# A change to a kernel

A Trainium2 kernel in raw Bass. Each change is traced through the code before it is run; then its result is given, and at the end why.

## The inputs

The reference program's inputs, by name, type and shape:

~~~text
x: float32 [16, 256, 256]
ctx_1024: float32 [16, 256, 256]
g_xattn: float32 [1]
g_ffn: float32 [1]
L0_xattn_W_kv: float32 [512, 256]
L0_xattn_b_kv: float32 [512]
L0_xattn_W_out: float32 [256, 256]
L0_xattn_b_out: float32 [256]
L0_ffn_gate_w: float32 [8, 256]
L0_ffn_w1: float32 [8, 256, 1024]
L0_ffn_w2: float32 [8, 1024, 256]
~~~

## The kernel

This version passes the check below. Parts that the changes do not touch are left out, as marked.

~~~python
from contextlib import ExitStack
import concourse.bass as bass
from concourse import mybir
def flamingo_gated_block_kernel(nc, x, ctx_in, g_xattn, g_ffn, W_kv, b_kv, W_out, b_out, gate_w, w1, w2, out):
    fp32 = mybir.dt.float32
    bf16 = mybir.dt.bfloat16
    f32r = mybir.dt.float32r
    u32 = mybir.dt.uint32
    ALU = mybir.AluOpType
    ACT = mybir.ActivationFunctionType
    AX = mybir.AxisListType
    B, T, D = x.shape
    E, _, F = w1.shape
    P = 128
    H = 16
    DK = D // H
    CAP = 2 * T // E
    G = 4
    BG = B // G
    J = T // P
    TG = BG * J
    DC = D // P
    FC = F // P
    PR = BG // 2
    START, EARLY, LATE, FIRST_ROUTING, ROUTING = (11, 11), (12, 11), (12, 13), (4, 13), (4, 13)
    HR = 8
    HV, HP = max(LATE), H - min(ROUTING)
    EPS = 1e-5
    Q = 4
    FQ = F // Q
    NT = G * TG
    NE = G * E
    LAG = 3
    XB = 6
    N0 = E + LAG
    R0 = BG * E
# ... lines 37 to 42 stand in the diff
    plain = [u for u in range(NT) if u not in AHEAD]
    order = {u: j for j, u in enumerate(plain)}
    routing = lambda s: s % TG == 2 and s > TG
    with_x = lambda t: t < N0 - 2 or routing(t + 1)
    x2_steps = lambda t: 3 * t - sum(with_x(u) for u in range(t))
    heads = lambda t: (START if t == 0 else FIRST_ROUTING if t == N0 - 1 else EARLY if t < N0 - 1 else
                       ROUTING if routing(t) else LATE)
    Sc_count = lambda t: t + 1 + min(t, N0 - 2)
    quarters = lambda s: [divmod(i, Q) for i in range(3 * s + min(s, 2), 3 * s + 3 + min(s + 1, 2))] if s < N0 - 1 else []
    assert 2 * CAP == P and TG == E and BG == 4 and n1 == NE - E - 2
# ... lines 53 to 56 left out
    w1_q = w1.rearrange("e (c p) (q f) -> e q p c f", p=P, q=Q)
    w2_d = w2.rearrange("e (f p) d -> e p f d", p=P)
    w1x_d = nc.dram_tensor("w1_parts", [E * Q, P, 2, DC, FQ], fp32).ap()
    xn_d = [nc.dram_tensor(f"xn_scratch{g}", [TG * P, D], fp32).ap() for g in range(G)]
    es = ExitStack()
    with es:
        def sb(name, shape, dt=fp32):
            return es.enter_context(nc.sbuf_tensor(name, shape, dt))
        def sb_overlaid(first, second):
            with nc.sbuf_tensor(*first) as one:
                pass
            return one, sb(*second)
        def sem(name):
            return es.enter_context(nc.semaphore(name))
        def sems(name, k):
            return [sem(f"{name}{i}") for i in range(k)]
# ... lines 73 to 78 left out
        row_base = sb("row_base", [P, 2, PR])
        wkvT = sb("wkvT", [P, DC, 2 * D])
        woT = sb("woT", [P, DC, D])
        gwT = sb("gwT", [P, DC, E])
        bias_b = sb("bias_b", [3, 3 * D], bf16)
        xt = sb("xt", [P, XB, D])
        ct = sb("ct", [P, 2, D])
        ctT = sb("ctT", [P, DC, P])
# ... lines 87 to 93 stand in the diff
        tree_b = sb("tree_b", [P, HP * DK * 4])
        tree_c = sb("tree_c", [P, HP * DK * 2])
        S = sb("S", [P, H * DK])
        Sc = sb("Sc", [P, H * DK])
        Ex = sb("Ex", [P, H * DK])
        den = sb("den", [P, H])
        co = sb("co", [P, D])
        con = sb("con", [P, D])
        coT = sb("coT", [P, DC, P])
# ... lines 103 to 118 left out
        xnT = sb("xnT", [P, DC, P])
# ... lines 120 to 134 left out
        ids = sb("ids", [P, 2, PR * E], u32)
        gts = sb("gts", [P, 2, PR * E])
        xg = sb("xg", [P, 2, PR, D])
        xin = sb("xin", [P, 2, 2, DC, BG * CAP], f32r)
        hl, hT = sb_overlaid(("hl", [P, 2, FC, BG * CAP], f32r), ("hT", [P, 2, FC, BG * CAP], fp32))
        bias_pc = hT[0:1].rearrange("o a f n -> o (a f n)").bitcast(bf16)[:, 0:9 * D].rearrange("o (k n) -> o k n", k=3)
# ... lines 141 to 159 stand in the diff
        out_bias_scaled = sem("out_bias_scaled")
        setup_t, wkvT_ready, rest_ready = sem("setup_t"), sem("wkvT_ready"), sem("rest_ready")
        bias_rows, bias_step, bias_moved = sem("bias_rows"), sem("bias_step"), sem("bias_moved")
        grec_ready, eps_ready, ve_set, shift_ready = sem("grec_ready"), sem("eps_ready"), sem("ve_set"), sem("shift_ready")
        shift2_ready = sem("shift2_ready")
        x_loaded, c_loaded = sems("x_loaded", XB), sems("c_loaded", 2)
        ca_loaded, caT_psum, caT_ready, kva_psum, kva_ready = (
            sem("ca_loaded"), sem("caT_psum"), sem("caT_ready"), sem("kva_psum"), sem("kva_ready"))
        ctT_psum, ctT_ready, kv_psum, kvs_ready = sem("ctT_psum"), sem("ctT_ready"), sem("kv_psum"), sem("kvs_ready")
        x_step, vex_ready, x2_step, ve_ready, rs_ready = (
            sem("x_step"), sem("vex_ready"), sem("x2_step"), sem("ve_ready"), sem("rs_ready"))
        q_ready, xn_ready = sem("q_ready"), sem("xn_ready")
        prodv_s, prodp_s, tree_s = sem("prodv_s"), sem("prodp_s"), sem("tree_s")
        prods_ready, sums_psum = sem("prods_ready"), sem("sums_psum")
        Sv_done, Sp_done, mx_done, Sc_ready, E_ready, den_done, rden_done = (
            sem("Sv_done"), sem("Sp_done"), sem("mx_done"), sem("Sc_ready"), sem("E_ready"), sem("den_done"), sem("rden_done"))
        cov_done, cop_done, con_ready = sem("cov_done"), sem("cop_done"), sem("con_ready")
        coT_psum, coT_ready, wo_psum, x2_ready = sem("coT_psum"), sem("coT_ready"), sem("wo_psum"), sem("x2_ready")
        x2_stored, xn_stored = sems("x2_stored", 2), sems("xn_stored", 2)
        xnT_psum, xnT_ready, lg_psum, lg_ready = sem("xnT_psum"), sem("xnT_ready"), sem("lg_psum"), sem("lg_ready")
        gstep, gexp_ready, pr_ready, prT_psum, work_ready, found8, round_done, lists_ready = (
            sem("gstep"), sem("gexp_ready"), sem("pr_ready"), sem("prT_psum"), sem("work_ready"), sem("found8"),
            sem("round_done"), sem("lists_ready"))
        route_psum, ids_ready, gts_ready = sem("route_psum"), sem("ids_ready"), sem("gts_ready")
        index_cast, late_moved, earlier_set, gap_made, gap_kept = (
            sem("index_cast"), sem("late_moved"), sem("earlier_set"), sem("gap_made"), sem("gap_kept"))
# ... lines 186 to 195 stand in the diff
        @block.sync
        def _(sp):
            def load_x(t):
                if t >= XB:
                    sp.wait_ge(x2_ready, t - XB + 1)
                sp.dma_start(xt[:, t % XB, :], x_t[t]).then_inc(x_loaded[t % XB], 16)
            def load_c(t):
                if t in AHEAD:
                    return
                j = order[t]
                if j >= 2:
                    sp.wait_ge(ctT_psum, j - 1)
                sp.dma_start(ct[:, j % 2, :], c_t[t]).then_inc(c_loaded[j % 2], 16)
            def store_x2(t):
                sp.wait_ge(x2_ready, t + 1)
                sp.dma_start(o_t[t], x2[:, t % 2, :]).then_inc(x2_stored[t % 2], 16)
            def store_xn(t):
                sp.wait_ge(xn_ready, t + 1)
                sp.dma_start(xn_d[t // TG][P * (t % TG):P * (t % TG) + P, :], xn[:, t % 2, :]).then_inc(xn_stored[t % 2], 16)
# ... lines 215 to 221 stand in the diff
                sp.dma_start(w1raw[:, e % 2, k], w1_q[e, k]).then_inc(raw_loaded[e % 2][k], 16)
# ... lines 223 to 232 stand in the diff
            load_c(0)
            sp.dma_start(gates[:, 0:1], g_xattn.rearrange("(a n) -> a n", a=1).broadcast_to([P, 1])).then_inc(gates_loaded, 16)
            sp.dma_start(gates[:, 1:2], g_ffn.rearrange("(a n) -> a n", a=1).broadcast_to([P, 1])).then_inc(gates_loaded, 16)
            for a in range(DC):
                sp.dma_start(worow[:, a, :], W_out[P * a:P * (a + 1), :]).then_inc(rest_loaded, 16)
            sp.dma_start(gwrow[:, :], gate_w).then_inc(rest_loaded, 16)
            load_x(1)
            load_c(1)
            sp.wait_ge(bias_step, 10)
            for k in range(3):
                sp.dma_start(bias_b[k:k + 1, :], bias_pc[0:1, k, :]).then_inc(bias_moved, 16)
# ... lines 244 to 246 left out
            for e in range(2):
                for k in range(Q):
                    load_raw(e, k)
            for s in range(NT):
# ... lines 251 to 253 left out
                if s == 6:
                    for i, u in enumerate(AHEAD):
                        sp.dma_start(ca[:, i, :], c_t[u]).then_inc(ca_loaded, 16)
                if s == 5 or s == 7:
                    load_w2((s - 5) // 2)
                if s == N0 - 1:
                    for k in range(Q):
                        sp.wait_ge(parts_stored[k], 16 * E)
                        load_w1(0, k)
                if 0 <= n and n + 1 < NE:
                    for k in range(2):
                        load_w1(n + 1, k)
# ... lines 266 to 277 left out
                if 0 <= n and n + 1 < NE:
                    for k in range(2, Q):
                        load_w1(n + 1, k)
                if 0 < s <= NT:
                    store_x2(s - 1)
                if 1 <= n and n + 1 < NE:
                    load_w2(n + 1)
            for k in range(2):
                load_w1(n1, k)
            store_xn(NT - 2)
            store_x2(NT - 1)
            load_w1(n1, 2)
# ... lines 290 to 299 stand in the diff
                sp.wait_ge(done, 16 * NE)
        @block.gpsimd
        def _(pool):
            def share(heads, in0, in1, dst, n_tree, done, root=None):
                full = [P, heads, DK, DK]
                in0, in1 = in0.unsqueeze(1).broadcast_to(full), in1.unsqueeze(2).broadcast_to(full)
                pv = prod_p[:, 0:heads * DK * DK].rearrange("p (h a b) -> p h a b", a=DK, b=DK)
                pool.tensor_tensor(pv, in0, in1, ALU.mult).then_inc(prodp_s, 1)
# ... lines 308 to 310 left out
                src = prod_p[:, 0:heads * DK * DK].rearrange("p (r b) -> p r b", b=DK)
                for k, buf in enumerate((tree_a, tree_b, tree_c)):
                    w = DK >> (k + 1)
                    nxt = buf[:, 0:heads * DK * w].rearrange("p (r b) -> p r b", b=w)
                    pool.tensor_tensor(nxt, src[:, :, 0:w], src[:, :, w:2 * w], ALU.add).then_inc(tree_s, 1)
                    pool.wait_ge(tree_s, 3 * n_tree + k + 1)
                    src = nxt
                pool.tensor_tensor(dst.rearrange("p (r b) -> p r b", b=1), src[:, :, 0:1], src[:, :, 1:2], ALU.add).then_inc(done, 1)
# ... lines 319 to 328 left out
            def kv_rows(t):
                return kva[:, AHEAD.index(t), :] if t in AHEAD else kvs[:, t % 2, :]
            def scores(t):
# ... lines 332 to 335 left out
                pool.wait_ge(kvs_ready, t + 1)
# ... lines 337 to 339 left out
            def values(t):
                hc = heads(t)[1]
                Vv = kv_rows(t)[:, D:2 * D].rearrange("p (d t) -> p d t", t=DK)
                Ev = Ex[:, :].rearrange("p (h t) -> p h t", t=DK)[:, hc:H, :]
                pool.wait_ge(E_ready, t + 1)
                if t > 0:
# ... lines 346 to 353 stand in the diff
                if n >= 2:
                    pool.wait_ge(xt_psum, n - 1)
                for p in range(PR):
                    pool.indirect_dma_start(out=xg[:, n % 2, p, :], out_offset=None, in_=xn_d[g][:, :],
# ... lines 358 to 365 stand in the diff
                    pool.wait_ge(y_ready, 2 * n + p + 1)
                    if n > 0:
                        pool.wait_ge(added[p], 16 * n)
                    pool.indirect_dma_start(out=out_rows[:, :],
                                            out_offset=bass.IndirectOffsetOnAxis(ap=ids[:, g % 2, p * E + e:p * E + e + 1], axis=0),
                                            in_=ys[:, n % 2, p, :], in_offset=None, element_offset=g * TG * P * D,
                                            compute_op=ALU.add).then_inc(added[p], 16)
            def rows_in(s):
                m = s - E - 1
                if m >= 0 and m % E != 0 and m < NE:
                    gather(m)
            def first_rows_in(s):
                m = s - E - 2
                if m >= 0 and m % E == 0 and m < NE:
                    gather(m)
            def rows_out(s):
                if 0 <= s - N0 - 2 < NE:
# ... lines 383 to 389 left out
            pool.tensor_scalar(minus_ident[:, :], ident[:, :], -1.0, None, ALU.mult).then_inc(minus_ready, 1)
            for beta in range(2):
                for p in range(PR):
                    ins = pool.memset(row_base[:, beta, p:p + 1], float(T * (2 * p + beta)))
            ins.then_inc(base_ready, 1)
# ... lines 395 to 411 left out
            gather(n1 + 1)
            rsqrt(NT + 3)
            add_rows(n1 - 3)
            add_rows(n1 - 2)
            gather(n1 + 2)
            gather(n1 + 3)
            add_rows(n1 - 1)
            add_rows(n1)
            for n in range(n1 + 4, NE):
                gather(n)
                add_rows(n - 3)
            for n in range(NE - 3, NE):
                add_rows(n)
        @block.vector
        def _(dve):
            def wait_apart(sem, value):
                dve.wait_ge(sem, value)
                dve.memset(spare[:, :], 0.0)
            def products(heads, in0, in1, dst, n, done):
# ... lines 431 to 433 left out
                dve.tensor_tensor(pv, in0, in1, ALU.mult).then_inc(prodv_s, 1)
                dve.wait_ge(prodv_s, n + 1)
                dve.tensor_reduce(dst, prod_v[:, 0:heads * DK * DK].rearrange("p (r b) -> p r b", b=DK), axis=AX.X, op=ALU.add).then_inc(done, 1)
            def summed_products(t, half):
# ... lines 438 to 447 left out
                else:
                    dve.wait_ge(kvs_ready, t + 1)
                dve.tensor_tensor(pv, Kp, qi, ALU.mult).then_inc(prods_ready, 1)
            def residual(t):
# ... lines 452 to 454 left out
                dve.tensor_tensor(x2[:, t % 2, :], S0[:, 0:D], xt[:, t % XB, :], ALU.add).then_inc(x2_ready, 1)
            def tile(t):
# ... lines 457 to 464 left out
                dve.wait_ge(kvs_ready, t + 1)
# ... lines 466 to 482 left out
                if summed(t):
                    dve.wait_ge(mx_done, Sc_count(t) - 1)
                    dve.tensor_tensor(Sd[:, 0:HR], Sm, sum_max[:, :].unsqueeze(2).broadcast_to([P, HR, DK]),
                                      ALU.subtract).then_inc(Sc_ready, 1)
                dve.wait_ge(mx_done, Sc_count(t))
                dve.tensor_tensor(Sd[:, h0:H], Sv[:, h0:H], row_max[:, h0:H].unsqueeze(2).broadcast_to([P, H - h0, DK]),
                                  ALU.subtract).then_inc(Sc_ready, 1)
# ... lines 490 to 496 left out
                dve.tensor_reduce(den[:, :], Ev, axis=AX.X, op=ALU.add).then_inc(den_done, 1)
                products(hc, Vp, Ev[:, 0:hc, :], co[:, 0:hc * DK], 2 * t + 1, cov_done)
                if 0 <= t - N0 + 1:
                    low_tokens(t - N0 + 1)
# ... lines 501 to 505 left out
                dve.wait_ge(cop_done, t + 1)
# ... lines 507 to 509 left out
                dve.tensor_tensor(con[:, :].rearrange("p (h d) -> p h d", d=DK), co[:, :].rearrange("p (h d) -> p h d", d=DK),
                                  row_rec.unsqueeze(2).broadcast_to([P, H, DK]), ALU.mult).then_inc(con_ready, 1)
# ... lines 512 to 514 left out
            def gate_start(g):
# ... lines 516 to 518 left out
                dve.tensor_tensor(v8(lgs), v8(lg), bc(gmx), ALU.subtract).then_inc(gstep, 1)
            def gate_probs(g):
# ... lines 521 to 525 left out
                dve.tensor_tensor(v8(pr), v8(pe_), bc(grec), ALU.mult).then_inc(pr_ready, 1)
# ... lines 527 to 530 left out
            def top_rounds(g, rounds):
                for r in rounds:
                    n = g * (CAP // 8) + r
                    eight = slice(8 * r, 8 * r + 8)
# ... lines 535 to 542 left out
            def lists_out(g):
# ... lines 544 to 548 left out
                dve.tensor_scalar(late_f[:, :], top_f[R0:R2, :], float(P), None, ALU.add).then_inc(late_moved, 1)
# ... lines 550 to 552 left out
                dve.tensor_tensor(id_gap[:, :], top_f[0:R0, :], backward(late_f), ALU.subtract).then_inc(gap_made, 1)
# ... lines 554 to 556 left out
                dve.tensor_tensor(id_gap[:, :], id_gap[:, :], earlier[:, :], ALU.mult).then_inc(gap_kept, 1)
                dve.wait_ge(gap_kept, g + 1)
                dve.tensor_tensor(lists2[:, 0], twice(id_gap[:, :]), twice(backward(late_f)), ALU.add).then_inc(lists_ready, 1)
# ... lines 560 to 563 left out
            def routes(g):
# ... lines 565 to 567 left out
                        dve.wait_ge(done, 16 * E * (g - 1))
                lists = XT[:, T:T + 2 * R0].rearrange("q (v p b e) -> q v p b e", v=2, b=2, e=E)
                for beta in range(2):
                    rows = slice(CAP * beta, CAP * (beta + 1))
                    dve.tensor_tensor(ids[rows, g % 2, :].rearrange("q (p e) -> q p e", e=E), lists[rows, 0, :, beta, :],
                                      row_base[rows, beta, :].unsqueeze(2).broadcast_to([CAP, PR, E]), ALU.add).then_inc(ids_ready, 1)
            def low_tokens(n):
# ... lines 575 to 602 stand in the diff
                src = row[0:1, 0:D].rearrange("o (t d two) -> o two t d", d=DK, two=2)
                hk = H // 2
                dve.tensor_copy(bias_row[0:1, D // 2 * half:D // 2 * (half + 1)].rearrange("o (t d) -> o t d", d=DK), src[:, 0])
                dve.tensor_copy(bias_row[0:1, D:2 * D].rearrange("o (d t) -> o t d", t=H)[:, hk * half:hk * (half + 1), :], src[:, 1]).then_inc(bias_rows, 1)
            def take_wkvT(c):
                dve.wait_ge(setup_t, c + 1)
                src = bank[4 + 2 * c]
# ... lines 610 to 613 left out
            for i, cols in enumerate((slice(0, 2 * D), slice(2 * D, 3 * D))):
                if i == 1:
                    for c in range(DC):
                        take_wkvT(c)
                    dve.wait_ge(out_bias_scaled, 1)
                for k in range(3):
                    dve.tensor_copy(bias_pc[0:1, k, cols], bias_row[0:1, cols]).then_inc(bias_step, 1)
                    dve.wait_ge(bias_step, 5 * i + 2 * k + 1)
                    if k < 2:
                        dve.tensor_tensor(bias_row[0:1, cols], bias_row[0:1, cols], bias_pc[0:1, k, cols], ALU.subtract).then_inc(bias_step, 1)
# ... lines 624 to 629 left out
            residual(NT - 1)
            low_tokens(n1)
            gate_start(gl)
            gate_probs(gl)
            take_probs(gl)
            top_rounds(gl, range(CAP // 16))
            low_tokens(n1 + 1)
# ... lines 637 to 643 stand in the diff
            def copy(dst, src, done):
                act.activation(dst, src, ACT.Copy).then_inc(done, 1)
            def take_caT(i):
                act.wait_ge(caT_psum, i + 1)
                if i >= 2:
                    act.wait_ge(kva_psum, i - 1)
                copy(caT[:, i % 2, :], YB[:, 0:D], caT_ready)
            def take_kva(i):
                act.wait_ge(kva_psum, i + 1)
                copy(kva[:, i, :], HB[i % 2][:, :], kva_ready)
            def take_ctT(t):
                if t in AHEAD:
# ... lines 656 to 658 left out
            def take_kv(t):
                if t in AHEAD:
                    act.wait_ge(kva_ready, NA)
                    act.wait_ge(con_ready, t - 1)
                    copy(KV[t % 2][:, :], kva[:, AHEAD.index(t), :], kvs_ready)
# ... lines 664 to 667 left out
                if t >= 2:
                    act.wait_ge(cop_done, t - 1)
                copy(kvs[:, t % 2, :], KV[t % 2][:, :], kvs_ready)
            def exponentials(t):
                act.wait_ge(Sc_ready, Sc_count(t))
                if t > 0:
                    act.wait_ge(cov_done, t)
                    act.wait_ge(cop_done, t)
                act.activation(Ex[:, :], Sc[:, :], ACT.Exp, scale=DK ** -0.5).then_inc(E_ready, 1)
# ... lines 677 to 679 left out
            def x_stats(t):
                act.wait_ge(x_loaded[t % XB], 16 * (t // XB) + 16)
                act.activation(x_junk[:, :], xt[:, t % XB, :], ACT.Copy, accum_out=x_sum[:, :]).then_inc(x_step, 1)
                act.wait_ge(x_step, 3 * t + 1)
                act.activation(x_mean[:, t % 4:t % 4 + 1], x_sum[:, :], ACT.Copy, scale=-1.0 / D).then_inc(x_step, 1)
# ... lines 685 to 690 left out
                act.activation(ve[:, 0:1], x_square[:, :], ACT.Identity, bias=eps[:, :], scale=1.0 / D).then_inc(vex_ready, 1)
            def x2_stats(t):
                if with_x(t):
# ... lines 694 to 696 left out
                    act.activation(x2[:, t % 2, :], S0[:, 0:D], ACT.Copy, accum_out=x2_sum[:, :]).then_inc(x2_ready, 1)
                    act.wait_ge(x2_ready, t + 1)
                else:
                    act.wait_ge(x2_ready, t + 1)
                    act.activation(x_junk[:, :], x2[:, t % 2, :], ACT.Copy, accum_out=x2_sum[:, :]).then_inc(x2_step, 1)
                    act.wait_ge(x2_step, x2_steps(t + 1) - 2)
                act.activation(x2_mean[:, t % 2:t % 2 + 1], x2_sum[:, :], ACT.Copy, scale=-1.0 / D).then_inc(x2_step, 1)
# ... lines 704 to 708 left out
                act.activation(ve[:, 1:2], x2_square[:, :], ACT.Identity, bias=eps[:, :], scale=1.0 / D).then_inc(ve_ready, 1)
            def make_q(t):
                act.wait_ge(rs_ready, t + 1)
                act.activation(x_shift[:, :], x_mean[:, t % 4:t % 4 + 1], ACT.Copy, scale=rs[:, t % 2, 0:1]).then_inc(shift_ready, 1)
# ... lines 713 to 716 left out
                act.activation(q[:, t % 2, :], xt[:, t % XB, :], ACT.Identity, bias=x_shift[:, :], scale=rs[:, t % 2, 0:1]).then_inc(q_ready, 1)
            def make_xn(t):
                act.wait_ge(rs_ready, t + 5)
                act.activation(x2_shift[:, :], x2_mean[:, t % 2:t % 2 + 1], ACT.Copy, scale=rs[:, t % 2, 1:2]).then_inc(shift2_ready, 1)
# ... lines 721 to 724 left out
                act.activation(xn[:, t % 2, :], x2[:, t % 2, :], ACT.Identity, bias=x2_shift[:, :], scale=rs[:, t % 2, 1:2]).then_inc(xn_ready, 1)
# ... lines 726 to 736 left out
            def take_probs(g):
# ... lines 738 to 740 left out
                copy(work[:, :], XT[0:R2, 0:P], work_ready)
            def take_gates(g):
                act.wait_ge(ids_ready, 2 * (g + 1))
                lists = XT[:, T:T + 2 * R0].rearrange("q (v p b e) -> q v p b e", v=2, b=2, e=E)
                for beta in range(2):
                    rows = slice(CAP * beta, CAP * (beta + 1))
                    act.activation(gts[rows, g % 2, :].rearrange("q (p e) -> q p e", e=E), lists[rows, 1, :, beta, :],
                                   ACT.Copy, scale=tanh_g[rows, 1:2]).then_inc(gts_ready, 1)
            def take_xh(n):
                act.wait_ge(xt_psum, n + 1)
# ... lines 751 to 771 stand in the diff
                    act.wait_ge(parts_stored[k], 16 * e)
                copy(w1s[:, k, 0], w1raw[:, e % 2, k], high_made)
            def take_low(e, k):
                act.wait_ge(low_psum, Q * e + k + 1)
                copy(w1s[:, k, 1], LB[(Q * e + k) % 3][:, :].rearrange("p (c f) -> p c f", c=DC), low_made)
            for a in range(DC):
# ... lines 778 to 788 left out
            act.activation(bias_row[0:1, 2 * D:3 * D], bias_row[0:1, 2 * D:3 * D], ACT.Copy, scale=tanh_g[0:1, 0:1]).then_inc(out_bias_scaled, 1)
# ... lines 790 to 793 left out
            for c in range(DC):
                act.wait_ge(setup_t, DC + c + 1)
                src = bank[5 + 2 * c]
                act.activation(woT[:, c, :], src[:, 0:D], ACT.Copy, scale=tanh_g[:, 0:1])
                act.activation(gwT[:, c, :], src[:, D:D + E], ACT.Copy).then_inc(rest_ready, 1)
# ... lines 799 to 830 left out
            for s in range(N0 - 1, NT):
                n = s - N0
                if routing(s):
# ... lines 834 to 868 left out
                    continue
# ... lines 870 to 891 left out
                elif s + 1 < NT:
# ... lines 893 to 896 left out
            n = n1 - 1
# ... lines 898 to 926 left out
            for n in range(NE - E, NE):
                gelu(n, 0)
                gelu(n, 1)
                if n + 1 < NE:
# ... lines 931 to 934 left out
            take_y(NE - 1)
        @block.tensor
        def _(pe):
            def transposes(dst, src, n):
                for c in range(n):
                    ins = pe.transpose(dst[:, P * c:P * (c + 1)], src[:, P * c:P * (c + 1)], ident[:, :])
                return ins
            def ctx_transposes(t):
                if t in AHEAD:
# ... lines 944 to 949 left out
                elif t > N0:
                    pe.wait_ge(x2_ready, t - 2)
                transposes(S0, ct[:, j % 2, :], DC).then_inc(ctT_psum, 1)
            def ahead_transposes(i):
# ... lines 954 to 956 left out
                transposes(YB, ca[:, i, :], DC).then_inc(caT_psum, 1)
            def ahead_kv(i):
# ... lines 959 to 961 left out
                for c in range(DC):
                    pe.matmul(HB[i % 2][:, :], caT[:, i % 2, P * c:P * (c + 1)], wkvT[:, c, :], start=(c == 0), stop=False)
                pe.matmul(HB[i % 2][:, :], ones_b[:, :], bias_b[:, 0:2 * D], start=False, stop=True).then_inc(kva_psum, 1)
            def project_kv(t):
                if t in AHEAD:
# ... lines 967 to 970 left out
                elif t >= 2:
                    pe.wait_ge(cov_done, t - 1)
                if t < 2:
# ... lines 974 to 976 left out
                    for c in range(DC):
                        pe.wait_ge(wkvT_ready, 2 * c + 2)
                        ins = pe.matmul(KV[t][:, :], ctT[:, c, :], wkvT[:, c, :], start=False, stop=(c == DC - 1))
                    ins.then_inc(kv_psum, 1)
                    return
                for c in range(DC):
# ... lines 983 to 986 left out
            def co_transposes(t):
# ... lines 988 to 990 left out
                transposes(S1, con[:, :], DC).then_inc(coT_psum, 1)
            def project_out(t):
# ... lines 993 to 999 left out
                for c in range(DC):
                    pe.matmul(S0[:, 0:D], coT[:, c, :], woT[:, c, :], start=(c == 0 and not with_x(t)), stop=False)
                pe.matmul(S0[:, 0:D], ones_b[:, :], bias_b[:, 2 * D:3 * D], start=False, stop=True).then_inc(wo_psum, 1)
            def xn_transposes(t):
# ... lines 1004 to 1006 left out
                transposes(S1, xn[:, t % 2, :], DC).then_inc(xnT_psum, 1)
            def logits(t):
                pe.wait_ge(xnT_ready, t + 1)
                for c in range(DC):
                    ins = pe.matmul(S1[:, D:D + E], xnT[:, c, :], gwT[:, c, :], start=(c == 0), stop=(c == DC - 1))
                ins.then_inc(lg_psum, 1)
            def prob_transposes(g):
                pe.wait_ge(pr_ready, g + 1)
                pe.wait_ge(xin_ready, E * g if g < gl else n1 + 1)
                pe.transpose(XT[0:R2, 0:P], pr[:, :, :, :].rearrange("p j b e -> p (j b e)"), ident[:, :]).then_inc(prT_psum, 1)
            def route_columns(g):
                pe.wait_ge(lists_ready, 2 * (g + 1))
                pe.wait_ge(xin_ready, E * g)
                for v in range(2):
                    ins = pe.matmul(XT[:, T + R0 * v:T + R0 * (v + 1)], lists2[:, v].rearrange("r b s -> r (b s)"),
                                    ident[0:R0, 0:R0], start=True, stop=True)
                ins.then_inc(route_psum, 1)
            def token_transposes(n):
                if n >= 1:
                    pe.wait_ge(xin_ready, n)
                if n % E == 0:
                    pe.wait_ge(gts_ready, 2 * (n // E + 1))
                if n == NE - E - 1:
                    pe.wait_ge(work_ready, G)
                for p in range(PR):
                    pe.wait_ge(xg_loaded[n % 2][p], 16 * (n // 2 + 1))
                    for c in range(DC):
# ... lines 1034 to 1040 stand in the diff
                    pe.wait_ge(kva_ready, NA)
                if 4 * n + k >= 2:
                    pe.wait_ge(h_ready, 4 * n + k - 1)
# ... lines 1044 to 1074 stand in the diff
                i = Q * e + k
                if i >= 3:
                    pe.wait_ge(low_made, i - 2)
                pe.matmul(LB[i % 3][:, :], ident[:, :], w1raw[:, e % 2, k].rearrange("p c f -> p (c f)"), start=True, stop=False)
                pe.matmul(LB[i % 3][:, :], minus_ident[:, :], w1s[:, k, 0].rearrange("p c f -> p (c f)"),
                          start=False, stop=True).then_inc(low_psum, 1)
            def score_sums(t):
# ... lines 1082 to 1084 left out
                for d in range(DK):
                    ins = pe.matmul(SP, ident[:, :], prod_s[:, HR * DK * d:HR * DK * (d + 1)], start=(d == 0), stop=(d == DK - 1))
                ins.then_inc(sums_psum, 1)
            def warm_up(n):
                for _ in range(n):
                    pe.transpose(XT[:, 0:P], ident[:, :], ident[:, :])
# ... lines 1091 to 1095 left out
            for c in range(DC):
                for a in range(4):
                    ins = pe.transpose(bank[4 + 2 * c][:, P * a:P * (a + 1)], wrow[:, a, P * c:P * (c + 1)], ident[:, :])
                ins.then_inc(setup_t, 1)
            project_kv(0)
            pe.wait_ge(rest_loaded, 3 * 16)
            for c in range(DC):
                cols = slice(P * c, P * (c + 1))
                for a in range(2):
                    pe.transpose(bank[5 + 2 * c][:, P * a:P * (a + 1)], worow[:, a, cols], ident[:, :])
                pe.transpose(bank[5 + 2 * c][:, D:D + E], gwrow[:, cols], ident[0:E, 0:E]).then_inc(setup_t, 1)
            ctx_transposes(1)
            pe.wait_ge(rest_ready, DC)
# ... lines 1109 to 1126 left out
            pe.wait_ge(low_made, Q * E)
            for s in range(N0 - 1, NT):
# ... lines 1129 to 1140 left out
                if not routing(s):
                    token_transposes(n + 1)
                if n >= 1:
                    outputs(n - 1, 0)
# ... lines 1145 to 1158 left out
                if n >= 1:
                    outputs(n - 1, 1)
# ... lines 1161 to 1163 left out
                if routing(s):
                    token_transposes(n + 1)
                if n < 0:
                    ahead_kv(3)
            n = n1 - 1
# ... lines 1169 to 1171 left out
            token_transposes(n + 1)
# ... lines 1173 to 1176 left out
            outputs(n - 1, 0)
            xn_transposes(NT - 1)
            logits(NT - 1)
            outputs(n - 1, 1)
# ... lines 1181 to 1183 left out
            hidden(n + 1, 1)
            token_transposes(n + 2)
            outputs(n, 0)
            outputs(n, 1)
            hidden(n + 1, 2)
            hidden(n + 1, 3)
# ... lines 1190 to 1200 stand in the diff
                if n + 1 < NE:
                    token_transposes(n + 1)
                outputs(n - 1, 0)
                hidden(n, 2)
                hidden(n, 3)
                outputs(n - 1, 1)
            outputs(NE - 1, 0)
            outputs(NE - 1, 1)
# ... lines 1209 to 1229 left out
~~~

## The check

Each version is built for the chip and then run in the instruction-level simulator with its race detector on. The run must end, and the outputs must be finite and agree with the reference within bounds. A version can fail by a data race, a semaphore race, a deadlock, NaN or inf, wrong values, a read of memory that it has not written, or a refusal by the build. The simulator fills memory that was never written with NaN and refuses most reads of bytes that still belong to an earlier tile. The race detector takes semaphore waits and drains, with what follows from them, as order. Queue order serves between TensorE's matmuls and transposes, except in the row-tile case below; on another engine it does not order a compute instruction's write after an earlier compute instruction's read, whatever the distance. It also counts as data races, when nothing orders them, two engines on one PSUM bank and 32-partition quadrant, reads included; two matmuls from different row tiles of one tiling mode into one bank and quadrant; and two Pool instructions in which different Q7 cores both read or both write the same 16 partitions, the cores being counted from each operand's start partition. A wait on an engine's compute instruction covers its earlier compute instructions. Most reads of SBUF or PSUM bytes last written under another tensor's name are refused, padding included.

## Change 1, to the kernel above

~~~diff
--- before.py
+++ after.py
@@ -37,6 +37,12 @@
     R2 = J * R0
     n1 = NT - N0 + 1
     gl = G - 1
+    n2 = NE - E
+    RING = Q + 3
+    expert = lambda n: n % E if n < n2 else NE - 1 - n
+    turn = lambda n, k: Q * (n - n2 - 1) + k
+    w2_slot = lambda n: n % 2 if n < n2 else (n + 1) % 2
+    split_turn = lambda n: n - n1 if n < n2 else n - n1 - 1
     summed = lambda t: 0 < t < N0 - 1
     AHEAD = (14, 16, 23, 30)
     NA = len(AHEAD)
@@ -87,7 +93,7 @@
         q = sb("q", [P, 2, D])
         kvs = sb("kvs", [P, 2, 2 * D])
         hp1, prod_v = sb_overlaid(("hp1", [P, HV * DK * DK], f32r), ("prod_v", [P, HV * DK * DK], fp32))
-        prod_p = sb("prod_p", [P, HP * DK * DK])
+        w1_more, prod_p = sb_overlaid(("w1_more", [P, RING - Q, 2, DC, FQ], fp32), ("prod_p", [P, HP * DK * DK], fp32))
         wrow = prod_v[:, 0:4 * D].rearrange("p (a c) -> p a c", c=D)
         bias_row = prod_v[0:1, 6 * D:9 * D]
         tree_a = sb("tree_a", [P, HP * DK * 8])
@@ -141,19 +147,23 @@
         w1in, w1s = sb_overlaid(("w1in", [P, Q, 2, DC, FQ], fp32), ("w1s", [P, Q, 2, DC, FQ], f32r))
         w2l, w2s = sb_overlaid(("w2l", [P, 2, FC, D], f32r), ("w2s", [P, 2, FC, D], fp32))
         w2h1, w1raw = sb_overlaid(("w2h1", [P, 2, FC, D], f32r), ("w1raw", [P, 2, Q, DC, FQ], fp32))
-        w2h0, ahead = sb_overlaid(("w2h0", [P, FC, D], f32r), ("ahead", [P, FC, D], fp32))
+        ahead = sb("ahead", [P, FC, D])
         ca, caT = ahead[:, 0:NA, :], ahead[:, NA:NA + 2, :]
         kva = w1raw[:, :, :, :, :].rearrange("p a q c f -> p (a q) (c f)")
-        w2h = [w2h0[:, :, :], w2h1[:, 0]]
+        w2_room = [w2s[:, 0], w1raw[:, :, :, :, :].rearrange("p a q c f -> p (a q c f)")[:, FC * D:2 * FC * D].rearrange("p (f d) -> p f d", d=D)]
+        w2_parts = [w2l, w2h1]
+        w2lo, w2hi = [w2l[:, 0], w2h1[:, 1]], [w2l[:, 1], w2h1[:, 0]]
         hp0, prod_s = sb_overlaid(("hp0", [P, FC, BG * CAP], f32r), ("prod_s", [P, DK * HR * DK], fp32))
         worow = prod_s[:, 0:2 * D].rearrange("p (a c) -> p a c", c=D)
         gwrow = prod_s[0:E, 2 * D:3 * D]
         hh = [hp0[:, :, :], hp1[:, 0:FC * BG * CAP].rearrange("p (f n) -> p f n", f=FC)]
         ys = sb("ys", [P, 2, PR, D])
+        w1_quarter = lambda i: w1_more[:, i % RING] if i % RING < RING - Q else w1in[:, i % RING - (RING - Q)]
         bank = [es.enter_context(nc.psum_tensor(f"bank{i}", [P, 512], fp32)) for i in range(8)]
         KV, S0, S1, HB, YB, XT = bank[0:2], bank[2], bank[3], bank[4:6], bank[6], bank[7]
         LB = HB + [XT]
         SP = YB[:, 0:HR * DK]
+        y_bank = lambda n, p: bank[2 * (n % 2) + p]
         rest_loaded = sem("rest_loaded")
         setup_loaded, setup_b, gates_loaded, gates_tanh = sem("setup_loaded"), sem("setup_b"), sem("gates_loaded"), sem("gates_tanh")
         ident_ready, consts_ready, base_ready = sem("ident_ready"), sem("consts_ready"), sem("base_ready")
@@ -186,10 +196,11 @@
         xg_loaded, xt_psum, xh_ready, xin_ready = (
             [sems("xg_even", 2), sems("xg_odd", 2)], sem("xt_psum"), sem("xh_ready"), sem("xin_ready"))
         w2h_ready, w2l_ready, hh_ready, hl_ready = sem("w2h_ready"), sem("w2l_ready"), sem("hh_ready"), sem("hl_ready")
-        w1_loaded, w2_loaded = sems("w1_loaded", Q), sems("w2_loaded", 2)
+        w1_loaded, w2_loaded, ring_loaded = sems("w1_loaded", Q), sems("w2_loaded", 2), sems("ring_loaded", RING)
         raw_loaded, high_made, low_psum, low_made, parts_stored = (
             [sems("raw_even", Q), sems("raw_odd", Q)], sem("high_made"), sem("low_psum"), sem("low_made"), sems("parts_stored", Q))
         minus_ready = sem("minus_ready")
+        y_half = sem("y_half")
         h_psum, h_ready, y_psum, y_ready = sem("h_psum"), sem("h_ready"), sem("y_psum"), sem("y_ready")
         added = sems("added", PR)
         block = es.enter_context(nc.Block())
@@ -215,7 +226,7 @@
             def load_w1(n, k):
                 if n > 0:
                     sp.wait_ge(h_psum, Q * (n - 1) + k + 1)
-                sp.dma_start(w1in[:, k], w1x_d[Q * (n % E) + k]).then_inc(w1_loaded[k], 16)
+                sp.dma_start(w1in[:, k], w1x_d[Q * expert(n) + k]).then_inc(w1_loaded[k], 16)
             def load_raw(e, k):
                 if e > 1:
                     sp.wait_ge(low_psum, Q * (e - 2) + k + 1)
@@ -223,10 +234,24 @@
             def store_parts(e, k):
                 sp.wait_ge(low_made, Q * e + k + 1)
                 sp.dma_start(w1x_d[Q * e + k], w1s[:, k].bitcast(fp32)).then_inc(parts_stored[k], 16)
+            def load_w1_ring(n, k):
+                i = turn(n, k)
+                if i < RING - Q:
+                    sp.wait_ge(cop_done, NT)
+                else:
+                    sp.wait_ge(h_psum, Q * (n2 + 1) + i - RING + 1)
+                sp.dma_start(w1_quarter(i), w1x_d[Q * expert(n) + k]).then_inc(ring_loaded[i % RING], 16)
             def load_w2(n):
-                if n >= 2:
-                    sp.wait_ge(y_psum, 2 * (n - 1))
-                sp.dma_start(w2s[:, n % 2, :, :], w2_d[n % E]).then_inc(w2_loaded[n % 2], 16)
+                if n < n1 + 1:
+                    if n >= 2:
+                        sp.wait_ge(y_psum, 2 * (n - 1))
+                    sp.dma_start(w2s[:, n % 2, :, :], w2_d[n % E]).then_inc(w2_loaded[n % 2], 16)
+                    return
+                if n == n1 + 1:
+                    sp.wait_ge(kvs_ready, max(AHEAD) + 1)
+                else:
+                    sp.wait_ge(y_psum, 2 * (n - 2 if n == n2 + 1 else n - 1))
+                sp.dma_start(w2_room[w2_slot(n)], w2_d[expert(n)]).then_inc(w2_loaded[w2_slot(n)], 16)
             sp.dma_start(con[0:1, 0:D], b_kv.rearrange("(o a n) -> o a n", o=1, a=2)[:, 0, :]).then_inc(setup_b, 16)
             sp.dma_start(co[0:1, 0:D], b_kv.rearrange("(o a n) -> o a n", o=1, a=2)[:, 1, :]).then_inc(setup_b, 16)
             sp.dma_start(bias_row[0:1, 2 * D:3 * D], b_out.rearrange("(o n) -> o n", o=1)).then_inc(setup_b, 16)
@@ -290,10 +315,19 @@
             store_xn(NT - 1)
             load_w1(n1, 3)
             load_w2(n1)
-            for n in range(n1 + 1, NE):
+            load_w2(n1 + 1)
+            for k in range(Q):
+                load_w1(n1 + 1, k)
+            for k in range(RING - Q):
+                load_w1_ring(n2 + 1, k)
+            load_w2(n2 + 1)
+            for n in range(n2, NE):
                 for k in range(Q):
-                    load_w1(n, k)
-                load_w2(n)
+                    i = Q * (n - n2) + k + RING - Q
+                    if i < Q * (E - 1):
+                        load_w1_ring(n2 + 1 + i // Q, i % Q)
+                if n > n2 and n + 1 < NE:
+                    load_w2(n + 1)
             for stored in x2_stored + xn_stored:
                 sp.wait_ge(stored, 16 * NT // 2)
             for done in added:
@@ -346,8 +380,8 @@
                     pool.wait_ge(con_ready, t)
                 share(H - hc, Vv, Ev, co[:, hc * DK:H * DK], 2 * t + 1, cop_done)
             def gather(n):
-                g, e = n // E, n % E
-                if e == 0:
+                g, e = n // E, expert(n)
+                if n % E == 0:
                     pool.wait_ge(ids_ready, 2 * (g + 1))
                     for stored in xn_stored:
                         pool.wait_ge(stored, 16 * (TG // 2) * (g + 1))
@@ -358,8 +392,8 @@
                                             in_offset=bass.IndirectOffsetOnAxis(ap=ids[:, g % 2, p * E + e:p * E + e + 1], axis=0)
                                             ).then_inc(xg_loaded[n % 2][p], 16)
             def add_rows(n):
-                g, e = n // E, n % E
-                if e == 0:
+                g, e = n // E, expert(n)
+                if n % E == 0:
                     for stored in x2_stored:
                         pool.wait_ge(stored, 16 * (TG // 2) * (g + 1))
                 for p in range(PR):
@@ -575,28 +609,57 @@
                 dve.wait_ge(xh_ready, n + 1)
                 dve.tensor_tensor(xin[:, n % 2, 1].rearrange("p c n -> p (c n)"), XT[:, :],
                                   xin[:, n % 2, 0].rearrange("p c n -> p (c n)").bitcast(fp32), ALU.subtract).then_inc(xin_ready, 1)
-            def split_w2(n):
-                dve.wait_ge(w2_loaded[n % 2], 16 * (n // 2) + 16)
-                if n >= NE - E + 2:
-                    dve.wait_ge(y_psum, 2 * (n - 1))
-                for k in range(2):
+            def split_w2(n, halves=(0, 1)):
+                m, v = split_turn(n), w2_slot(n)
+                raw = w2_room[v]
+                if halves[0] == 0:
+                    dve.wait_ge(w2_loaded[v], 16 * (n1 // 2 + 1 + max(0, n - n1 - 1) // 2))
+                    if n == n1:
+                        dve.wait_ge(y_psum, 2 * n)
+                for k in halves:
                     fs = slice(FC // 2 * k, FC // 2 * (k + 1))
-                    dve.tensor_copy(w2h[n % 2][:, fs, :], w2s[:, n % 2, fs, :]).then_inc(w2h_ready, 1)
-                    dve.wait_ge(w2h_ready, 2 * (n - NE + E) + k + 1)
-                    dve.tensor_tensor(w2l[:, n % 2, fs, :], w2s[:, n % 2, fs, :], w2h[n % 2][:, fs, :].bitcast(fp32), ALU.subtract).then_inc(w2l_ready, 1)
+                    dve.tensor_copy(w2hi[v][:, fs, :], raw[:, fs, :]).then_inc(w2h_ready, 1)
+                    dve.wait_ge(w2h_ready, 2 * m + k + 1)
+                    dve.tensor_tensor(w2lo[v][:, fs, :], raw[:, fs, :], w2hi[v][:, fs, :].bitcast(fp32), ALU.subtract).then_inc(w2l_ready, 1)
+            def low_hidden(n, k):
+                fs = slice(FC // Q * k, FC // Q * (k + 1))
+                dve.wait_ge(h_ready, Q * n + k + 1)
+                dve.tensor_tensor(hl[:, n % 2, fs, :], hT[:, n % 2, fs, :], hh[n % 2][:, fs, :].bitcast(fp32), ALU.subtract).then_inc(hl_ready, 1)
+            def add_halves(n):
+                g, e = n // E, expert(n)
+                for p in range(PR):
+                    if (n, p) == (NE - 1, 1):
+                        return
+                    dve.wait_ge(y_half, 2 * (n - n1) + p + 1)
+                    col = gts[:, g % 2, p * E + e:p * E + e + 1]
+                    dve.scalar_tensor_tensor(ys[:, n % 2, p, :], y_bank(n, p)[:, D:2 * D], col, ys[:, n % 2, p, :],
+                                             op0=ALU.mult, op1=ALU.add).then_inc(y_ready, 1)
             def split_experts():
-                n0 = NE - E
-                for n in range(n0, NE):
-                    for k in range(Q):
-                        if k == 2:
-                            if n + 1 < NE:
-                                low_tokens(n + 1)
-                            split_w2(n)
-                        fs = slice(FC // Q * k, FC // Q * (k + 1))
-                        dve.wait_ge(h_ready, Q * n + k + 1)
-                        dve.tensor_copy(hh[n % 2][:, fs, :], hT[:, n % 2, fs, :]).then_inc(hh_ready, 1)
-                        dve.wait_ge(hh_ready, Q * (n - n0) + k + 1)
-                        dve.tensor_tensor(hl[:, n % 2, fs, :], hT[:, n % 2, fs, :], hh[n % 2][:, fs, :].bitcast(fp32), ALU.subtract).then_inc(hl_ready, 1)
+                split_w2(n1, (0,))
+                low_hidden(n1, 0)
+                low_hidden(n1, 1)
+                split_w2(n1, (1,))
+                low_hidden(n1, 2)
+                low_hidden(n1, 3)
+                low_tokens(n2)
+                split_w2(n1 + 1)
+                low_hidden(n1 + 1, 0)
+                low_hidden(n1 + 1, 1)
+                low_hidden(n1 + 1, 2)
+                low_hidden(n1 + 1, 3)
+                low_tokens(n2 + 1)
+                add_halves(n1)
+                for n in range(n2, NE):
+                    low_hidden(n, 0)
+                    low_hidden(n, 1)
+                    if n2 < n and n + 1 < NE:
+                        low_tokens(n + 1)
+                    if n > n2:
+                        split_w2(n)
+                    low_hidden(n, 2)
+                    low_hidden(n, 3)
+                    add_halves(n - 1)
+                add_halves(NE - 1)
             dve.memset(ones_b[:, :], 1.0).then_inc(consts_ready, 1)
             dve.wait_ge(setup_b, 3 * 16)
             for half, row in enumerate((con, co)):
@@ -637,7 +700,6 @@
             top_rounds(gl, range(CAP // 16, CAP // 8))
             lists_out(gl)
             routes(gl)
-            low_tokens(NE - E)
             split_experts()
         @block.scalar
         def _(act):
@@ -751,21 +813,23 @@
                 copy(xin[:, n % 2, 0].rearrange("p c n -> p (c n)"), XT[:, :], xh_ready)
             def gelu(n, k):
                 act.wait_ge(h_psum, Q * n + k + 1)
+                if n >= n1:
+                    act.activation(hh[n % 2][:, 2 * k:2 * k + 2, :].rearrange("p f n -> p (f n)"), HB[k % 2][:, :], ACT.Gelu).then_inc(hh_ready, 1)
                 act.activation(hT[:, n % 2, 2 * k:2 * k + 2, :].rearrange("p f n -> p (f n)"), HB[k % 2][:, :], ACT.Gelu).then_inc(h_ready, 1)
             def take_y(n):
-                g, e = n // E, n % E
+                g, e = n // E, expert(n)
                 if n < NE - 1:
                     act.wait_ge(y_psum, 2 * n + 2)
-                if e == 0:
+                if n % E == 0:
                     act.wait_ge(gts_ready, 2 * (g + 1))
                 for p in range(PR):
                     if n == NE - 1:
                         act.wait_ge(y_psum, 2 * n + p + 1)
                     if n >= 2:
                         act.wait_ge(added[p], 16 * (n - 1))
-                    y = XT[:, 0:D] if (n, p) == (NE - 1, 1) else YB[:, D * p:D * (p + 1)]
-                    act.activation(ys[:, n % 2, p, :], y, ACT.Copy,
-                                   scale=gts[:, g % 2, p * E + e:p * E + e + 1]).then_inc(y_ready, 1)
+                    y = YB[:, D * p:D * (p + 1)] if n < n1 else y_bank(n, p)[:, 0:D]
+                    act.activation(ys[:, n % 2, p, :], y, ACT.Copy, scale=gts[:, g % 2, p * E + e:p * E + e + 1]
+                                   ).then_inc(y_ready if n < n1 or (n, p) == (NE - 1, 1) else y_half, 1)
             def make_high(e, k):
                 act.wait_ge(raw_loaded[e % 2][k], 16 * (e // 2 + 1))
                 if e > 0:
@@ -1034,7 +1098,13 @@
                         ins = pe.transpose(XT[:, D * c + P * p:D * c + P * (p + 1)], xg[:, n % 2, p, P * c:P * (c + 1)], ident[:, :])
                 ins.then_inc(xt_psum, 1)
             def hidden(n, k):
-                pe.wait_ge(w1_loaded[k], 16 * (n + 1))
+                if n <= n2:
+                    pe.wait_ge(w1_loaded[k], 16 * (min(n, n2 - 1) + 1))
+                    w1q = w1in[:, k]
+                else:
+                    i = turn(n, k)
+                    pe.wait_ge(ring_loaded[i % RING], 16 * (i // RING + 1))
+                    w1q = w1_quarter(i)
                 if k == 0:
                     pe.wait_ge(xin_ready, n + 1)
                 if 4 * n + k < 2:
@@ -1044,31 +1114,37 @@
                 terms = [(c, w, x_) for c in range(DC) for w, x_ in ((0, 0), (0, 1), (1, 0))]
                 for f in range(2):
                     for m, (c, w, x_) in enumerate(terms):
-                        ins = pe.matmul(HB[k % 2][:, D * f:D * (f + 1)], w1in[:, k, w, c, P * f:P * (f + 1)].bitcast(f32r),
+                        ins = pe.matmul(HB[k % 2][:, D * f:D * (f + 1)], w1q[:, w, c, P * f:P * (f + 1)].bitcast(f32r),
                                         xin[:, n % 2, x_, c, :], start=(m == 0), stop=(m == len(terms) - 1))
                 ins.then_inc(h_psum, 1)
             def outputs(n, p):
-                last = n >= NE - E
-                m = n - (NE - E)
+                cols = slice(P * p, P * (p + 1))
                 if p == 0:
-                    if not last:
+                    if n < n1:
                         pe.wait_ge(w2_loaded[n % 2], 16 * (n // 2) + 16)
                         pe.wait_ge(h_ready, 4 * n + 4)
-                    if n > 0:
+                    if n > n1 + 1:
+                        pe.wait_ge(y_ready, 2 * (n - 1))
+                    elif 0 < n < n1:
                         pe.wait_ge(y_ready, 2 * n)
-                cols = slice(P * p, P * (p + 1))
-                dst = XT[:, 0:D] if (n, p) == (NE - 1, 1) else YB[:, D * p:D * (p + 1)]
+                if n < n1:
+                    for f in range(FC):
+                        ins = pe.matmul(YB[:, D * p:D * (p + 1)], hT[:, n % 2, f, cols], w2s[:, n % 2, f, :], start=(f == 0), stop=(f == FC - 1))
+                    ins.then_inc(y_psum, 1)
+                    return
+                m, v = n - n1, w2_slot(n)
+                y, whole = y_bank(n, p), (n, p) != (NE - 1, 1)
                 for f in range(FC):
-                    if not last:
-                        ins = pe.matmul(dst, hT[:, n % 2, f, cols], w2s[:, n % 2, f, :], start=(f == 0), stop=(f == FC - 1))
-                        continue
                     if p == 0 and f % (FC // 2) == 0:
-                        pe.wait_ge(w2l_ready, 2 * m + f // (FC // 2) + 1)
+                        pe.wait_ge(w2l_ready, 2 * split_turn(n) + f // (FC // 2) + 1)
                     if p == 0 and f % (FC // Q) == 0:
                         pe.wait_ge(hl_ready, Q * m + f // (FC // Q) + 1)
-                    pe.matmul(dst, hh[n % 2][:, f, cols], w2h[n % 2][:, f, :], start=(f == 0), stop=False)
-                    pe.matmul(dst, hh[n % 2][:, f, cols], w2l[:, n % 2, f, :], start=False, stop=False)
-                    ins = pe.matmul(dst, hl[:, n % 2, f, cols], w2h[n % 2][:, f, :], start=False, stop=(f == FC - 1))
+                    if whole:
+                        pe.matmul(y[:, :], hh[n % 2][:, f, cols], w2_parts[v][:, :, f, :], start=(f == 0), stop=False)
+                    else:
+                        pe.matmul(y[:, 0:D], hh[n % 2][:, f, cols], w2hi[v][:, f, :], start=(f == 0), stop=False)
+                        pe.matmul(y[:, 0:D], hh[n % 2][:, f, cols], w2lo[v][:, f, :], start=False, stop=False)
+                    ins = pe.matmul(y[:, 0:D], hl[:, n % 2, f, cols], w2hi[v][:, f, :], start=False, stop=(f == FC - 1))
                 ins.then_inc(y_psum, 1)
             def low_part(e, k):
                 pe.wait_ge(high_made, Q * e + k + 1)
@@ -1190,11 +1266,11 @@
             route_columns(gl)
             hidden(n + 2, 0)
             hidden(n + 2, 1)
-            outputs(n + 1, 0)
-            outputs(n + 1, 1)
-            token_transposes(n + 3)
             hidden(n + 2, 2)
             hidden(n + 2, 3)
+            outputs(n + 1, 0)
+            token_transposes(n + 3)
+            outputs(n + 1, 1)
             for n in range(NE - E, NE):
                 hidden(n, 0)
                 hidden(n, 1)
~~~

### Trace

1. The diff, hunk by hunk.
- Constants: n2, RING, `expert`, `turn`, `w2_slot`, `split_turn`.
- Buffers: w1_more overlays prod_p; ahead stands alone; w2_room, w2_parts, w2lo, w2hi and `w1_quarter` are new views.
- PSUM: `y_bank` is bank[2*(n%2)+p].
- Semaphores: ring_loaded (7) and y_half.
- SP: `load_w1` uses `expert`; `load_w1_ring` is new; `load_w2` and the tail loop are rewritten.
- Pool: `gather` and `add_rows` use `expert`.
- DVE: split_w2, low_hidden, add_halves, split_experts; one low_tokens call moves.
- ACT: gelu also writes hh; take_y increments y_half or y_ready.
- PE: hidden reads the ring; outputs writes two halves; the tail is reordered.

2. Sizes. KV is [P, 512] and holds 2*D columns, so D=256 and DC=2. BG=4 and G=4 give B=16. TG==E with 2*CAP==128 leaves T=32E. One gelu covers two FC chunks in each of four quarters, so FC=8 and FQ=256. `n1 == NE - E - 2` with NT=NE and N0=E+3 holds; E=8 is taken (NE=32, N0=11, n1=22, n2=24).

3. Do experts and slots agree? expert(23)=7 and expert(24)=31-24=7, so 24 reuses 23's weights. w2_slot gives 22→0, 23→1, 24→1, 25→0; split_turn gives 0, 1, 1, 2. hidden(24,k) waits `min(n, n2 - 1) + 1` = 24 loads, and 0..23 make exactly 24. Consistent.

4. Ring: is a slot overwritten early? w1_more and prod_p are both 3072 fp32 words (3·2·2·256 and HP=12 times 256). Turns 0 to 2 wait `cop_done, NT`, after Pool's last use of prod_p. Turn 3 goes to w1in[0] and waits h_psum 4·25+3-7+1=97, which is hidden(24,0). Turn 7 takes slot 0 and waits 101, which is hidden(25,0), the reader of turn 0. The last turn, 27, waits 121, the reader of turn 20. Reads are under the names that the DMAs wrote. Nothing is overwritten early.

5. w2 rooms. load_w2(22) fills w2s[:,0]. split_w2(22) writes hi into w2l[:,1], the bytes of w2s[:,1] that outputs(21) reads; `dve.wait_ge(y_psum, 2 * n)` = 44 covers that. Slot 1's raw data sits in the second half of w1raw; kva occupies the first half, rows 0 to 3. split_w2(23) writes hi over kva, after kvs_ready 31 through the load and after DVE's own cop_done wait for tile 31. load_w2(25) waits y_psum 46 (outputs(22), slot 0's last reader); load_w2(26) waits 50 (outputs(24), slot 1's). The w2_loaded targets are 12 for n=22 and 23, 13 for 25 and 26, and 16 for 31, matching the loads issued. These bytes are safe.

6. hh and hl. PE no longer waits on hh_ready, but hl_ready follows `dve.wait_ge(h_ready, Q * n + k + 1)`, and ACT's hh write precedes that h_ready increment. gelu(24,0) rewrites hh[0] only after h_psum of hidden(24,0), queued on PE behind outputs(22,1). That settles the reuse.

7. Banks. outputs(22) takes banks 0 and 1, the old KV; outputs(23) takes 2 and 3. Tile 31's readers finish before lists_ready 8, which route_columns(gl) awaits. outputs(24) reuses 0 and 1 and waits y_ready 46: 44 from ACT's n<22, then two from add_halves(22). Both halves have been read by then. Each DVE read follows ACT's read of the same bank through y_half. The new scalar_tensor_tensor has one PSUM tensor input, which is legal. The split moving operand is [P,2,256] = 512 columns, one bank.

8. Cycles? DVE reaches low_tokens(25) before add_halves(22). It needs token_transposes(25), behind hidden(24,1) on PE, which does not need add_halves(22). gather(25) precedes add_rows(22) on Pool. split_w2(25) needs y_psum 46, which PE reaches before hidden(24). load_w2(26) waits 50 and the loads behind it serve only later experts. The ACT tail (898-926, 931-934) is left out; the printed lines show no cycle.

9. Who increments y_ready at the end? take_y:
`.then_inc(y_ready if n < n1 or (n, p) == (NE - 1, 1) else y_half, 1)`.
So ACT takes it to 44, DVE's add_halves adds 45 to 63 for (22,0) through (31,0), and ACT adds one more for (31,1). The first handover is ordered: DVE waits y_half, which ACT increments after its 44th y_ready. Is the second one ordered?

10. ACT's (31,1) waits `y_psum, 2 * n + p + 1` = 64 and `added[1]` ≥ 16·30. The latter covers add_rows(29,1), so y_ready 60. y_psum 64 follows outputs(31,1) on PE; outputs(31,0) waited y_ready 2·30=60 and hl_ready through low_hidden(31,3). In DVE's order low_hidden(31,3) comes before add_halves(30) and add_halves(31). Nothing ACT waits for follows DVE's increments 61, 62 and 63. y_half runs only from ACT to DVE and gives no order back.

11. Consequence at the waiter. Pool's add_rows waits `y_ready, 2 * n + p + 1`: 61 and 62 for expert turn 30, 63 for (31,0). With 62 DVE increments done and ACT's (31,1) landed, 63 is met while DVE's (31,0) sum may still be writing ys[:,1,0,:]; the scatter DMA would then read it. ACT's increment can likewise stand in for 61 or 62. Engines are independent and synchronize only through semaphores, as the Trainium skill's architecture page states; that DVE is usually quicker than eight chunks of matmul is no order. Before the change ACT alone incremented y_ready, so this is new.

12. Weighing. Slots, ring, banks and names close on quoted lines. The open place is y_ready at the last expert, two unordered incrementers with waits between them. A detector that works on order finds it on any schedule, as a wait that different increments can meet; the resulting ys overlap is secondary. A semaphore race is the forecast.

Verdict before the run: it fails with a semaphore race (chance of passing: 10 in 100).

### Result

The version failed with a semaphore race.

~~~text
SemaphoreRace: Activation (I-5934) increments semaphore 231:y_ready from 63 to 64 and is not ordered after Pool (I-2198)'s wait for it >= 61, which can be met by DVE (I-3721) (incremented it to 61) and also by this update: on hardware the wait may pass after either.
~~~

## Trying a fix

Steps 9 to 11 already found this: ACT's increment of `y_ready` from 63 to 64 is (31,1), and Pool's wait for 61 is `add_rows(30)` at p=0, whose count DVE should supply. One cure is to order ACT after DVE's increments 61 to 63; a wait in `take_y` supplies that and keeps the handover.

~~~diff
--- before.py
+++ after.py
@@ -826,4 +826,6 @@
                     if n == NE - 1:
                         act.wait_ge(y_psum, 2 * n + p + 1)
+                        if p == 1:
+                            act.wait_ge(y_ready, 2 * n + 1)
                     if n >= 2:
                         act.wait_ge(added[p], 16 * (n - 1))
~~~

With n=31 the new wait asks for 63, which DVE reaches at `add_halves(31)`, p=0. ACT's increment then follows every increment that Pool's waits for 61, 62 and 63 count. The new risk is a cycle, but DVE needs only `y_half` 19, which ACT gives at (31,0), before this wait; the `added` waits reach only turn 29. The main doubt is a second fault in the rewritten tail that this race hid, perhaps beside left-out lines. Chance of passing: 84 in 100.

The patched version passed the check.

The run confirms the added wait at its one place. The patched version was not run on a chip. It cures the fault: ACT now adds its last count only after DVE has made 63. What it gives up is an overlap, since ACT's copy for (31,1) can no longer start before DVE's sum for (31,0) is done. The waits and banks of the change stay, and the check reports no second place to mend.

## Why change 1 failed

The deciding rule is settled for counting waits: an increment that a wait did not count is safe when it is ordered after that wait, or after the increments that it counted, and races when it is ordered after neither and the wait can also be met by it in place of a counted one. Before change 1, `take_y` alone incremented `y_ready`.

A chip is exposed too (not run): if DVE lags, Pool can scatter `ys` before DVE adds its half.

The trace in hindsight. Steps 9 to 11 decided it: step 9 found the two incrementers, step 10 showed that ACT's waits reach only to 60, and step 11 named the Pool waits 61 to 63.

One false count, in step 11: "With 62 DVE increments done". DVE has made only 18 by then; the other 44 are ACT's. The argument stands with `y_ready` at 62. Step 6 also errs in "PE no longer waits on hh_ready": the wait that the diff removes is DVE's, and the old `outputs` already waited on `hl_ready`; the step's conclusion stands.

Step 2 took E=8; the message's counts fit NE=32. Step 8 left the unprinted ACT tail open: the failing run reached the last increment, and the patched version ran to the end in the simulator. The `ys` overlap called secondary in step 12 is absent from the patched version, where a count of 63 requires DVE's own last increment.

To carry over. When a change moves some increments of a counting semaphore to another engine, check any increment left on the old engine: it must be ordered after every earlier-valued wait it could meet, or after the increments that such a wait counts, or have its own semaphore.
